# A change to a kernel

A Trainium2 kernel in raw Bass. Each change is traced through the code before it is run; then its result is given, and at the end why.

## The inputs

From the reference program:

~~~python
kernel_name = 'mk_conv_preact_d2_conv_nhwc128_r2_2c2d84'
~~~

The reference program's inputs, by name, type and shape:

~~~text
x: float32 [1, 256, 256, 64]
L0_conv_mask: float32 [1, 256, 256]
L0_conv_ln_in_w: float32 [64]
L0_conv_ln_in_b: float32 [64]
L0_conv_w_ap: float32 [64, 64]
L0_conv_b_ap: float32 [64]
L0_conv_w_ag: float32 [64, 64]
L0_conv_b_ag: float32 [64]
L0_conv_w_bp: float32 [64, 64]
L0_conv_b_bp: float32 [64]
L0_conv_w_bg: float32 [64, 64]
L0_conv_b_bg: float32 [64]
L0_conv_w_g: float32 [64, 64]
L0_conv_b_g: float32 [64]
L0_conv_w_z: float32 [64, 64]
L0_conv_b_z: float32 [64]
L0_conv_ln_out_w: float32 [64]
L0_conv_ln_out_b: float32 [64]
L1_conv_alpha_in: float32 [1]
L1_conv_beta_in: float32 [1]
L1_conv_W_la: float32 [64, 64]
L1_conv_b_la: float32 [64]
L1_conv_W_ga: float32 [64, 64]
L1_conv_b_ga: float32 [64]
L1_conv_W_lb: float32 [64, 64]
L1_conv_b_lb: float32 [64]
L1_conv_W_gb: float32 [64, 64]
L1_conv_b_gb: float32 [64]
L1_conv_alpha_o: float32 [1]
L1_conv_beta_o: float32 [1]
L1_conv_W_go: float32 [64, 64]
L1_conv_b_go: float32 [64]
L1_conv_W_lo: float32 [64, 64]
L1_conv_b_lo: float32 [64]
~~~

## The kernel

This version passes the check below. Parts that the changes do not touch are left out, as marked.

~~~python
import numpy as np
from contextlib import ExitStack
import concourse.bass as bass
from concourse import mybir
ROWS = 256
COLS = 256
CH = 64
P = 128
ROW = 2 * CH
GR = 4
NG = ROWS // GR
BANK = 512
CHUNK = 16
NQ = CH // CHUNK
LOAD_ROWS = 16
LOAD_SLOTS = 4
# ... lines 17 to 21 left out
HG = HR // GR
HS = 4
AHEAD = 4
PR1 = 16
# ... lines 26 to 34 stand in the diff
AP = 2
W_G = NQ * QW
# ... lines 37 to 41 left out
UB = 8
SPLIT_ROWS = ((0, 2, 4, 6), (0, 2, 3, 5, 7))
EPS = 1e-5
Z_SCALE = 2.0 ** 8
# ... lines 46 to 56 stand in the diff
    i32 = mybir.dt.int32
    ALU = mybir.AluOpType
    ACT = mybir.ActivationFunctionType
    ds = bass.ds
    x_tok = x[0].rearrange("r (p q) c -> p r (q c)", q=2)
# ... lines 62 to 67 stand in the diff
        def sb(name, cols, dt=f32):
            return ctx.enter_context(nc.sbuf_tensor(name, [P, cols], dt))
        def sem(name):
            return ctx.enter_context(nc.semaphore(name))
        XT_ALL = sb("XT_ALL", NG * BANK)
        XT = XT_ALL[:, :].rearrange("p (r n) -> p r n", n=P)
        halves = XT_ALL[:, :].bitcast(f16)
        AB = sb("AB", 2 * 2 * CHUNK * ROWS)
        CF = sb("CF", C_N)
# ... lines 77 to 79 left out
        ONES3 = sb("ONES3", P, bf16)
        MS = sb("MS", 2 * BANK)
        S1 = sb("S1", BANK)
        WK = sb("WK", 8 * BANK)
        BIASR = sb("BIASR", W_G, bf16)
        REC = sb("REC", 6 * NG)
        rows_tmp = sb("rows_tmp", 2 * ROWS // 4)
        VEC = sb("VEC", V_N)
        T = sb("T", 36)
        table_tmp = sb("table_tmp", 12)
        PS = ctx.enter_context(nc.psum_tensor("PS", [P, 8, BANK], f32))
        w_hi, w_lo = (EFF[:, 0:E_Z].bitcast(f16)[:, i * E_Z:(i + 1) * E_Z] for i in range(2))
        def half(g, i):
            return halves[:, ds(g * (2 * BANK) + i * BANK, BANK)]
# ... lines 94 to 102 left out
        ones = CF[:, C_ONES:C_ONES + P]
        bias_all = RAW[:, 0:W_Z]
        shift_all = EFF[:, E_Z:E_N]
        xs = AB[:, 0:LOAD_SLOTS * LOAD_ROWS * ROW].rearrange("p (s r m) -> p s r m", s=LOAD_SLOTS, m=ROW)
        at = LOAD_SLOTS * LOAD_ROWS * ROW
        def part(n):
# ... lines 109 to 122 stand in the diff
        lnb_all = part(P)
        diag = part(P)
        out_sq = part(P)
        assert at <= 2 * 2 * CHUNK * ROWS
# ... lines 127 to 129 left out
        kt = AB[:, 0:PS1 * PR1 * P].rearrange("p (s n) -> p s n", s=PS1)
        ob = AB[:, PS1 * PR1 * P:2 * PS1 * PR1 * P].rearrange("p (s n) -> p s n", s=PS1)
# ... lines 132 to 137 stand in the diff
        pn = WK[:, 0:2 * BANK].rearrange("p (s r m) -> p s r m", s=2, m=ROW)
        pt = WK[:, 6 * BANK:8 * BANK].rearrange("p (s n) -> p s n", s=2)
        sg = [WK[:, 4 * BANK:5 * BANK], WK[:, 5 * BANK:6 * BANK], MS[:, 0:BANK], MS[:, BANK:2 * BANK]]
        maskT = MS[:, 0:BANK].rearrange("p (q r) -> p q r", q=2)
        S2 = MS[:, BANK:2 * BANK]
        brow1 = MS[:, 0:W_N]
        spare, spare_bf = rows_tmp[:, :], WK[:, 8 * BANK - P // 2:8 * BANK].bitcast(bf16)
        bias_rest, bias_sum = WK[:, 4 * BANK:4 * BANK + W_G], WK[:, 5 * BANK:5 * BANK + W_G]
        bias_part = WK[:, 6 * BANK:6 * BANK + W_G // 2].bitcast(bf16)
        rstd2 = S1[:, :].rearrange("p (q r) -> p q r", q=2)
        ident_in = sem("ident_in")
        mask_in = sem("mask_in")
# ... lines 150 to 153 left out
        tr_done = sem("tr_done")
        xt_ready = sem("xt_ready")
        bn_done = sem("bn_done")
        mask_tr = sem("mask_tr")
        mask_ready = sem("mask_ready")
        dve_step = sem("dve_step")
        dve_chain = sem("dve_chain")
        s1_done = sem("s1_done")
        small_in = sem("small_in")
        small_out = sem("small_out")
        var_ready = sem("var_ready")
        std_ready = sem("std_ready")
        norm_ready = sem("norm_ready")
        folded = sem("folded")
        hi_done = sem("hi_done")
        lo_done = sem("lo_done")
        lo_done_v = sem("lo_done_v")
# ... lines 171 to 174 left out
        weights_ready = sem("weights_ready")
        mm1_done = sem("mm1_done")
# ... lines 177 to 184 stand in the diff
        msk_done = sem("msk_done")
        msk_done_v = sem("msk_done_v")
# ... lines 187 to 211 left out
        z_done = sem("z_done")
        y_done = sem("y_done")
# ... lines 214 to 220 stand in the diff
                body(i)
            with eng.Fori(peeled, n if last is None else n - 1) as i:
                body(i)
            if last is not None:
# ... lines 225 to 233 stand in the diff
            v = u % 4
            fours = n4 + u // 4
            if v in MASKS_V:
                return msk_done_v, fours * len(MASKS_V) + MASKS_V.index(v) + 1
            return msk_done, fours * MASKS_P + sum(w not in MASKS_V for w in range(v + 1))
        def mask_tile(eng, n4, u):
            rows = maskT[:, :, ds(n4 * (4 * PR) + u * PR, PR)]
            return eng.tensor_tensor(ab[:, :, :, ds(n4 * (4 * PR) + u * PR, PR)], sig[:, u],
                                     rows.unsqueeze(2).to_broadcast([P, 2, 2 * CHUNK, PR]), ALU.mult)
        def reached(eng, semaphore, value):
            if not isinstance(value, int) or value > 0:
                eng.wait_ge(semaphore, value)
        @block.sync
        def _(sp):
            def load_x(row, s):
                for h in range(2):
                    sp.dma_start(xs[:, s, h * LOAD_ROWS // 2:(h + 1) * LOAD_ROWS // 2, :],
                                 x_tok[:, ds(row + h * LOAD_ROWS // 2, LOAD_ROWS // 2), :]).then_inc(xs_in[s], 16)
            sp.dma_start(CF[:, :], consts).then_inc(ident_in, 16)
            load_x(0 * LOAD_ROWS, 0)
            load_x(1 * LOAD_ROWS, 1)
            sp.dma_start(maskn.rearrange("p (h c) -> p h c", h=2),
                         mask[0].rearrange("(h p) c -> p h c", h=2)).then_inc(mask_in, 16)
            load_x(2 * LOAD_ROWS, 2)
            load_x(3 * LOAD_ROWS, 3)
            with sp.Fori(1, ROWS // LOAD_ROWS // LOAD_SLOTS) as t4:
                for s in range(LOAD_SLOTS):
                    row = sp.snap(t4 * (LOAD_SLOTS * LOAD_ROWS) + s * LOAD_ROWS)
# ... lines 262 to 269 stand in the diff
                    sp.dma_start(RAW[:, :], w1).then_inc(raw1_in, 16)
                def store_pair(q, pair):
                    sp.wait_ge(st_ready, q * CHUNK + (2 * pair + 2 + CH * layer))
# ... lines 273 to 293 left out
                def load_rows(row, s):
                    for h in range(2):
                        sp.dma_start(xb[:, s, h * HR // 2:(h + 1) * HR // 2, :],
                                     x_tok[:, ds(row + h * HR // 2, HR // 2), :]).then_inc(xb_in[s], 16)
# ... lines 298 to 300 left out
                if layer == 1:
# ... lines 302 to 309 left out
                    for s in range(2):
                        sp.wait_ge(p_stored[s], 16 * (CH // 4) * 5)
# ... lines 312 to 343 left out
                with sp.Fori(0, NB // 2 - 1) as b2:
                    for s in range(2):
                        for h in range(2):
                            slot = 2 * s + h
# ... lines 348 to 359 left out
        def _(pe):
            def mm(dst, lhsT, rhs, start=True, stop=True):
                return nc.tensor.matmul(dst, lhsT, rhs, start=start, stop=stop)
            pe.wait_ge(ident_in, 16)
            def transpose_loads(t4):
                for s in range(LOAD_SLOTS):
                    for u in range(LG):
# ... lines 367 to 372 left out
                        last.then_inc(tr_done, 1)
# ... lines 374 to 383 left out
            def small(pairs):
                smalls[0] += 1
                pe.wait_ge(small_in, smalls[0])
                for args in pairs:
                    last = mm(*args)
                last.then_inc(small_out, 1)
# ... lines 390 to 392 left out
            pe.wait_ge(consts_in, 16 * N_CONSTS)
# ... lines 394 to 396 left out
            def fold_weights():
                small([(PS[:, 5, 0:W_G], drop, wW[:, 0:W_G], True, False),
                       (PS[:, 5, 0:W_G], lnb_col, RAW[:, 0:W_G], False, False),
                       (PS[:, 5, 0:W_G], bsel, brow0[0:2, 0:W_G], False, True),
                       (PS[:, 6, 0:P], drop, wW[:, W_G:W_Z], True, False),
                       (PS[:, 6, 0:P], lnb_col, RAW[:, W_G:W_Z], False, False),
                       (PS[:, 6, 0:P], bsel, brow0[0:2, W_G:W_Z], False, True),
                       (PS[:, 6, P:2 * P], cm, wW[:, W_Z:W_N]),
                       (PS[:, 6, 2 * P:3 * P], lnb_all, RAW[:, W_Z:W_N], True, False),
# ... lines 406 to 442 stand in the diff
                    dst = bank[:, r * ROW:(r + 1) * ROW]
                    hi, lo = (half(g, i)[:, r * P:(r + 1) * P] for i in range(2))
                    mm(dst, hi, w_hi[:, ds(column, ROW)], True, False)
                    mm(dst, hi, w_lo[:, ds(column, ROW)], False, False)
                    return mm(dst, lo, w_hi[:, ds(column, ROW)], False, True)
# ... lines 448 to 481 left out
                def project_gate(g):
# ... lines 483 to 486 left out
                    else:
# ... lines 488 to 490 left out
                        mm(bank, hi, half(g, 1), False, True).then_inc(gate1_done, 1)
                def chunk(q):
# ... lines 493 to 506 left out
                    for c in range(CHUNK):
                        reached(pe, free, q * CHUNK + (max(c - 3, 0) + CH * layer))
                        for h in range(2):
                            dst = PS[:, 4 + c % 4, h * ROWS:(h + 1) * ROWS]
# ... lines 511 to 518 left out
                if layer == 1:
# ... lines 520 to 522 left out
                    pe.wait_ge(x1split_done, NG)
                pe.wait_ge(folded, layer + 1)
                if layer == 0:
                    pe.wait_ge(lo_done, AHEAD)
# ... lines 527 to 536 stand in the diff
                        add_bias(0, n, False).then_inc(proj_done[1], 1)
                for q in range(NQ):
                    chunk(q)
                if layer == 1:
                    small([(PS[:, 7, 0:1], ones, T[:, 0:1])])
# ... lines 542 to 544 left out
                    for step in range(NG + 2):
                        g = step
                        if g < NG:
# ... lines 548 to 550 left out
                            mm(PS[:, 4 + g % 2, :], EFF[:, E_Z:E_N],
                               kt[:, g // PG1 % PS1, g % PG1 * BANK:(g % PG1 + 1) * BANK]).then_inc(z1_done, 1)
# ... lines 553 to 567 left out
                for step in range(NG + 3):
# ... lines 569 to 590 left out
                    if 0 <= g < NG:
# ... lines 592 to 596 left out
                        else:
                            pe.wait_ge(sg_done, NG)
# ... lines 599 to 604 left out
                pe.wait_ge(y_done, NG)
                pe.wait_ge(pt_ready, NG)
# ... lines 607 to 613 left out
        def _(act):
            def transposed(t4):
                for g in range(LG * LOAD_SLOTS):
                    n = t4 * (LG * LOAD_SLOTS) + g
                    act.wait_ge(tr_done, n + 1)
                    nc.scalar.activation(XT[:, ds(n * GR, GR), :].rearrange("p r n -> p (r n)"), PS[:, g % 4, :],
                                         ACT.Copy).then_inc(xt_ready, 1)
            transposed(0)
            act.wait_ge(mask_tr, 1)
            nc.scalar.activation(maskT.rearrange("p q r -> p (q r)"), PS[:, 7, :], ACT.Copy).then_inc(mask_ready, 1)
# ... lines 624 to 626 left out
            def load_table(function):
                nc.scalar.activation(table_tmp[:, tables[0]:tables[0] + 1], CF[:, C_ONES:C_ONES + 1], function)
                tables[0] += 1
            def root(n, dst, src, ahead=True):
                if ahead:
                    load_table(ACT.Sqrt)
                act.wait_ge(var_ready, n)
# ... lines 634 to 659 stand in the diff
                    for u in us:
                        n = q * NP + (n8 * UB + u)
                        act.wait_ge(proj_done[layer], n + 1)
                        if layer == 0:
                            done = masks_before(q * (NP // 4) + n8 * (UB // 4) - 1, u)
# ... lines 665 to 670 left out
                def chunk(q, last=False):
# ... lines 672 to 678 left out
                    for c in range(CHUNK):
# ... lines 680 to 687 left out
                        if layer == 1:
                            nc.scalar.activation(st1[:, s, c % 2], PS[:, 4 + c % 4, :], ACT.Identity,
                                                 scale=T[:, 29:30]).then_inc(st_ready, 1)
                        else:
# ... lines 692 to 694 left out
                            nc.scalar.activation(sqp, PS[:, 4 + c % 4, :], ACT.Square).then_inc(sqp_ready, 1)
                gates(0, 0, range(AP))
                rounds(act, chunk, NQ, 1, lambda q: chunk(q, last=True))
                if layer == 1:
                    def gate1_steps(g0, ks, evictions):
                        for k in ks:
# ... lines 701 to 703 left out
                            nc.scalar.activation(gate1[:, k % 4], PS[:, k % 4, :], ACT.Sigmoid,
                                                 bias=T[:, 32:33], scale=T[:, 28:29]).then_inc(gate1_ready, 1)
                            if evictions:
                                evict(g - 4, k - 4)
                    def evict(g, k):
# ... lines 709 to 712 left out
                        nc.scalar.activation(ob[:, s, k % PG1 * BANK:(k % PG1 + 1) * BANK], PS[:, 6 + k % 2, :],
                                             ACT.Copy).then_inc(ob_ready, 1)
# ... lines 715 to 730 left out
                def finish_steps(g0, n_steps, lo):
                    for k in range(n_steps):
                        g = g0 + k
                        if lo[0] <= k < lo[1]:
                            act.wait_ge(tb_done, g + 1)
                            reached(act, z_done, g - 1)
                            nc.scalar.activation(pt[:, k % 2], PS[:, 4 + k % 2, :], ACT.Copy).then_inc(pt_ready, 1)
                            ahead = isinstance(g, int) and g < AHEAD
                            act.wait_ge(g_done, g + 1)
                            reached(act, xadd_done, g - 3)
                            nc.scalar.activation(sg[k % 4], PS[:, k if ahead else k % 2, :], ACT.Sigmoid,
                                                 scale=T[:, 22:23]).then_inc(sg_done, 1)
                        if lo[2] <= k < lo[3]:
                            h = g - 4
                            act.wait_ge(x1tr_done, h + 1)
                            act.wait_ge(bn_done, h + (1 + NG))
# ... lines 747 to 750 left out
                with act.Fori(1, NG // 16) as i:
                    finish_steps(i * 16, 16, (0, 16, 0, 16))
                finish_steps(NG, 4, (0, 0, 0, 4))
                root(NT + 3, T[:, 5:6], T[:, 4:5])
                root(NT + 4, T[:, 17:18], T[:, 16:17], ahead=False)
# ... lines 756 to 770 stand in the diff
                        if u not in MASKS_V:
                            pool.wait_ge(prod_done[0], q * NP + (n4 * 4 + (u + 1)))
                            mask_tile(nc.gpsimd, n4, u).then_inc(msk_done, 1)
            pool.wait_ge(weights_ready, 1)
            def finish_steps(g0, n_steps, lo):
                for k in range(n_steps):
                    g = g0 + k
                    if lo[0] <= k < lo[1]:
# ... lines 779 to 785 left out
                        dst = pn[:, k % 2].rearrange("p r (q c e) -> p q c r e", q=2, e=2)
                        rs = rstd2[:, 1, ds(g * GR, GR)].unsqueeze(1).unsqueeze(3)
                        nc.gpsimd.tensor_tensor(dst[:, 1], src[:, 1, :, u * GR:(u + 1) * GR, :],
                                                rs.to_broadcast([P, CH // 2, GR, 2]), ALU.mult).then_inc(pn_done_p, 1)
                    if lo[2] <= k < lo[3]:
                        h, slot, u = g - 3, (k - 3) // HG % HS, (k - 3) % HG
                        if u == 0:
                            pool.wait_ge(xb_in[slot], g0 * 2 + (32 if k >= 3 else 0))
                        pool.wait_ge(y_done, h + 1)
                        rows = xb[:, slot, u * GR:(u + 1) * GR, :].rearrange("p r m -> p (r m)")
                        nc.gpsimd.tensor_tensor(rows, rows, sg[(k + 1) % 4], ALU.add).then_inc(xadd_done, 1)
# ... lines 797 to 805 left out
            def x1_sum(g, k):
                reached(pool, back_done, g - 3)
                nc.gpsimd.tensor_tensor(x1sum[:, k % 4], half(g, 0), half(g, 1), ALU.add).then_inc(x1sum_done, 1)
# ... lines 809 to 814 left out
        def _(dve):
            steps = [0]
            counts = {"small": 0}
            def step(ins):
                steps[0] += 1
                ins.then_inc(dve_step, 1)
                dve.wait_ge(dve_step, steps[0])
# ... lines 822 to 847 left out
            def largest_weight(meanwhile=lambda: None, with_bias=False):
# ... lines 849 to 854 left out
                V.tensor_scalar(diag, ident, col(20), None, ALU.mult).then_inc(small_in, 1)
# ... lines 856 to 870 left out
            def split_weights(done):
                gates = w_hi[:, E_G:E_Z], w_lo[:, E_G:E_Z], wW[:, W_G:W_Z]
                tiles = [gates]
                for t in range(2):
                    rows = slice(t * CH, (t + 1) * CH)
# ... lines 876 to 878 left out
                for hi, lo, w in tiles:
                    ins = V.tensor_copy(hi, w)
                    ins.then_inc(dve_step, 1)
                steps[0] += len(tiles)
                dve.wait_ge(dve_step, steps[0])
                for hi, lo, w in tiles[:-1]:
                    V.tensor_tensor(lo, w, hi, ALU.subtract).then_inc(dve_step, 1)
# ... lines 886 to 888 left out
                done(V.tensor_tensor(lo, w, hi, ALU.subtract))
            step(V.memset(BROW[:, :], 0.0))
            step(V.memset(EFF[:, :], 0.0))
# ... lines 892 to 898 stand in the diff
                    dve.wait_ge(xt_ready, n + 1)
                    V.bn_stats(REC[:, ds(n * 6, 6)], XT[:, ds(n * GR, GR), :].rearrange("p r n -> p (r n)")
                               ).then_inc(bn_done, 1)
            with dve.Fori(0, ROWS // LOAD_ROWS // LOAD_SLOTS) as t4:
                record(t4)
            dve.wait_ge(bn_done, NG)
            group_norm(1)
            dve.wait_ge(consts_in, 16 * N_CONSTS)
            V.tensor_scalar(cs, NCF[:, L_CM:L_CM + P], col(6), None, ALU.mult).then_inc(small_in, 1)
# ... lines 908 to 914 left out
            V.tensor_scalar(lnb_all, ones, VEC[:, V_OB:V_OB + 1], None, ALU.mult).then_inc(small_in, 1)
# ... lines 916 to 925 left out
            step(V.scalar_tensor_tensor(col(24), PS[:, 7, 2 * P:2 * P + 1], float(CH), col(24), ALU.mult, ALU.add))
            step(V.tensor_copy(col(26), PS[:, 6, 3 * P:3 * P + 1]))
            step(V.scalar_tensor_tensor(col(24), col(26), col(26), col(24), ALU.mult, ALU.add))
            V.tensor_scalar(col(24), col(24), 3.0, 1e-20, ALU.mult, ALU.add).then_inc(bound_ready, 1)
            step(V.tensor_scalar(MS[:, 0:BANK], MS[:, 0:BANK], col(22), None, ALU.mult))
# ... lines 931 to 991 stand in the diff
            step(V.tensor_scalar(col(24), col(24), 2.0, None, ALU.mult))
# ... lines 993 to 999 stand in the diff
                        n = q * NP + (n8 * UB + u)
                        dve.wait_ge(sig_done, n + (1 + NQ * NP * layer))
# ... lines 1002 to 1011 left out
                def chunk(q):
                    with dve.Fori(0, NP // UB) as n8:
                        products(q, n8)
                    for c in range(CHUNK):
                        s = (c // 2) % 2
                        dve.wait_ge(st_ready, q * CHUNK + (c + 1 + CH * layer))
                        if layer == 0:
                            reached(dve, acc_done, q * CHUNK + c)
                            V.tensor_tensor(S1[:, :], S1[:, :], st[:, s, :, c % 2], ALU.add).then_inc(s1_done, 1)
                            dve.wait_ge(sqp_ready, q * CHUNK + (c + 1))
                            dve.wait_ge(s1_done, q * CHUNK + (c + 1))
                            V.tensor_tensor(S2, S2, sqp, ALU.add).then_inc(acc_done, 1)
# ... lines 1024 to 1030 stand in the diff
                    rounds(dve, chunk, NQ, 0)
                dve.wait_ge(acc_done, CH * (layer + 1))
                if layer == 0:
# ... lines 1034 to 1036 left out
                    V.tensor_scalar(var, var, 0.0, EPS, ALU.max, ALU.add).then_inc(var_ready, 1)
                    dve.wait_ge(std_ready, NT + 2)
                    def rstd_rows(i):
                        def rows(tile):
# ... lines 1041 to 1047 left out
                else:
                    V.bn_aggr(T[:, 0:2], REC[:, :]).then_inc(small_in, 1)
# ... lines 1050 to 1052 left out
                    V.scalar_tensor_tensor(col(3), col(7), col(7), col(1), ALU.mult, ALU.add).then_inc(small_in, 1)
                    answer()
                    V.tensor_scalar(col(4), PS[:, 7, 2:3], 1.0 / P, EPS, ALU.mult, ALU.add).then_inc(var_ready, 1)
# ... lines 1056 to 1058 left out
                    V.tensor_tensor(col(8), VEC[:, V_BO:V_BO + 1], col(7), ALU.subtract).then_inc(small_in, 1)
# ... lines 1060 to 1062 left out
                    def outputs(g, k):
                        dve.wait_ge(z1_done, g + 1)
                        dve.wait_ge(gate1_ready, g + 1)
                        V.scalar_tensor_tensor(gate1[:, k % 4], PS[:, 4 + k % 2, :], col(34), gate1[:, k % 4],
                                               ALU.add, ALU.mult).then_inc(y1_done, 1)
                        dve.wait_ge(x1sum_done, g + 1)
                        dve.wait_ge(y1_done, g + 1)
                        V.scalar_tensor_tensor(x1sum[:, k % 4], x1sum[:, k % 4], col(24), gate1[:, k % 4],
                                               ALU.mult, ALU.add).then_inc(o_done, 1)
# ... lines 1072 to 1075 left out
                def finish_steps(g0, n_steps, lo):
                    for k in range(n_steps):
                        g = g0 + k
                        if lo[0] <= k < lo[1]:
# ... lines 1080 to 1084 left out
                            dst = pn[:, k % 2].rearrange("p r (q c e) -> p q c r e", q=2, e=2)
                            tile = src[:, 0, :, u * GR:(u + 1) * GR, :]
                            rs = rstd2[:, 0, ds(g * GR, GR)].unsqueeze(1).unsqueeze(3)
                            ins = V.tensor_tensor(dst[:, 0], tile, rs.to_broadcast([P, CH // 2, GR, 2]), ALU.mult)
# ... lines 1089 to 1114 left out
                if layer == 0:
# ... lines 1116 to 1126 left out
                    V.tensor_scalar(col(16), col(7), -1.0, EPS, ALU.mult, ALU.add).then_inc(var_ready, 1)
# ... lines 1128 to 1134 left out
                    largest_weight(lambda: V.tensor_scalar(shift_all, ones, col(8), None, ALU.mult).then_inc(small_in, 1),
# ... lines 1136 to 1155 left out
def shape_constants():
    k = np.arange(P)
    par, c = k // CH, k % CH
    same = (par[:, None] == par[None, :])
    eye = np.eye(P)
    consts = np.zeros((P, C_N))
    consts[:, C_ID:C_ID + P] = eye
    consts[:, C_GM:C_GM + P] = (c[:, None] // 2 == c[None, :] // 2) / 4
    consts[:, C_ONES:C_ONES + P] = 1
    consts[:, C_E0] = c == 0
    consts[:, C_NE0] = c != 0
    consts[:, C_E1] = c == 1
    consts[:, C_E2] = c == 2
# ... lines 1169 to 1187 stand in the diff
    import ml_dtypes
    a = {k: np.asarray(v) for k, v in inputs.items()}
    def weights(gate_a, gate_b, lin_a, lin_b, gate_o, lin_o):
        four = np.stack([gate_a, gate_b, lin_a, lin_b], 1).reshape(CH, 2, 2, NQ, CHUNK)
# ... lines 1192 to 1204 left out
    names1 = [L1 + n for n in ("W_ga", "W_gb", "W_la", "W_lb", "W_go", "W_lo")]
    bias0 = [L0 + n for n in ("b_ag", "b_bg", "b_ap", "b_bp", "b_g", "b_z")]
# ... lines 1207 to 1213 stand in the diff
        "w0": weights(*(a[n] for n in names0)),
        "w1": weights(*(a[n].T for n in names1)),
        "bias0": biases(*(a[n] for n in bias0)),
        "bias1": biases(*(a[n] for n in bias1)),
# ... lines 1218 to 1224 stand in the diff
    args = [nc.dram_tensor(n, v.shape, mybir.dt.from_np(v.dtype), kind="ExternalInput").ap()
            for n, v in arrays.items()]
    out = nc.dram_tensor("out", (1, ROWS, COLS, CH), mybir.dt.float32, kind="ExternalOutput").ap()
    build(nc, *args, out)
    r = run(nc, [arrays], core_ids=[0])
    return r.results[0]["out"]
~~~

## The check

Each version is built for the chip and then run in the instruction-level simulator with its race detector on. The run must end, and the outputs must be finite and agree with the reference within bounds. A version can fail by a data race, a semaphore race, a deadlock, NaN or inf, wrong values, a read of memory that it has not written, or a refusal by the build. The simulator fills memory that was never written with NaN and refuses most reads of bytes that still belong to an earlier tile. The race detector takes semaphore waits and drains, with what follows from them, as order. Queue order serves between TensorE's matmuls and transposes, except in the row-tile case below; on another engine it does not order a compute instruction's write after an earlier compute instruction's read, whatever the distance. It also counts as data races, when nothing orders them, two engines on one PSUM bank and 32-partition quadrant, reads included; two matmuls from different row tiles of one tiling mode into one bank and quadrant; and two Pool instructions in which different Q7 cores both read or both write the same 16 partitions, the cores being counted from each operand's start partition. A wait on an engine's compute instruction covers its earlier compute instructions. Most reads of SBUF or PSUM bytes last written under another tensor's name are refused, padding included.

## Change 1, to the kernel above

~~~diff
--- before.py
+++ after.py
@@ -26,9 +26,11 @@
 PG1 = PR1 // GR
 PS1 = 4
 NB1 = ROWS // PR1
-SPREAD_LAG = 5
-TG = 16
-NT = NG // TG
+QD = 4
+SIZES = (16, 16, 16, 8, 8)
+STARTS = tuple(sum(SIZES[:t]) for t in range(len(SIZES)))
+NT = len(SIZES)
+TAIL = 12
 QW = 4 * CHUNK
 PR = 2 * GR
 NP = ROWS // PR
@@ -46,11 +48,10 @@
 W_TOP = 2.0 ** 13
 X_TOP = 2.0 ** 15
 BIAS_SHARE = 2.0 ** -20
-SEL = 32 * 2 + 2 + 2 * (TG - 1) + 30
 C_ID, C_GM, C_ONES, C_E0, C_NE0, C_E1, C_E2, C_N = 0, 128, 256, 384, 385, 386, 387, 388
 L_CM, L_DROP, L_SEL, L_ECOL, L_BSEL, L_N = 0, 128, 256, 384, 512, 640
 V_LNW, V_LNB, V_OW, V_OB, V_AI, V_BI, V_AO, V_BO, V_N = range(9)
-def build(nc, x, mask, w0, w1, bias0, bias1, vecs, consts, norm_consts, spread, ones3, out):
+def build(nc, x, mask, w0, w1, bias0, bias1, vecs, consts, norm_consts, ones3, out):
     f32 = mybir.dt.float32
     bf16 = mybir.dt.bfloat16
     f16 = mybir.dt.float16
@@ -62,6 +63,7 @@
     out_tok = out[0].rearrange("r (p q) c -> p r (q c)", q=2)
     p_dram = nc.dram_tensor("p_scratch", [P, CH // 2, 2 * ROWS * 2], f32, kind="Internal").ap()
     k_dram = nc.dram_tensor("k_scratch", [2, CH, ROWS, P], f32, kind="Internal").ap()
+    r_dram = nc.dram_tensor("r_scratch", [QD, 2 * NG // QD, BANK], f32, kind="Internal").ap()
     p_blocks = p_dram.rearrange("p c (q r e) -> p (c q) (r e)", q=2, e=2)
     ctx = ExitStack()
     with ctx:
@@ -109,14 +111,14 @@
             nonlocal at
             at += n
             return AB[:, at - n:at]
-        zn = xs.rearrange("p s r m -> p (s r m)")[:, 0:8 * BANK].rearrange("p (s n) -> p s n", s=8)
+        flat = xs.rearrange("p s r m -> p (s r m)")
+        zn = flat[:, 0:4 * BANK].rearrange("p (s n) -> p s n", s=4)
+        sq = flat[:, 4 * BANK:8 * BANK].rearrange("p (s n) -> p s n", s=4)
         NCF = part(L_N)
         maskn = part(2 * COLS)
         brow0 = part(W_N)
-        spread_sb = part(TG * P // 2).bitcast(bf16)
-        sq = part(2 * BANK).rearrange("p (s n) -> p s n", s=2)
+        rb_ab = flat[:, 8 * BANK:16 * BANK].rearrange("p (s n) -> p s n", s=2)
         ve, sd, rt, tmp = (part(BANK) for _ in range(4))
-        parts3 = part(BANK // 2).bitcast(bf16)
         cs = part(P)
         wW = part(W_N)
         lnb_col = part(P)
@@ -132,6 +134,9 @@
         gate1 = WK[:, 0:4 * BANK].rearrange("p (s n) -> p s n", s=4)
         x1sum = WK[:, 4 * BANK:8 * BANK].rearrange("p (s n) -> p s n", s=4)
         st1 = WK[:, 4 * BANK:8 * BANK].rearrange("p (s e n) -> p s e n", s=2, e=2)
+        rb_wk = WK[:, :].rearrange("p (s n) -> p s n", s=2)
+        def scale_quad(k):
+            return rb_wk[:, k % 4] if k % 4 < 2 else rb_ab[:, k % 4 - 2]
         sig = WK[:, 0:4 * BANK].rearrange("p (s q k r) -> p s q k r", s=4, q=2, r=PR)
         st = WK[:, 4 * BANK:8 * BANK].rearrange("p (s n e) -> p s n e", s=2, e=2)
         sqp = WK[:, 2 * BANK:3 * BANK]
@@ -177,8 +182,11 @@
         zc_done = sem("zc_done")
         sq_ready = sem("sq_ready")
         mm2_done = sem("mm2_done")
-        rb_ready = sem("rb_ready")
-        bc_done = sem("bc_done")
+        rows_ready = sem("rows_ready")
+        rows_stored = sem("rows_stored")
+        rb_set = sem("rb_set")
+        rb_in = [sem(f"rb_in{s}") for s in range(4)]
+        hi_done_a = sem("hi_done_a")
         zn_done = sem("zn_done")
         proj_done = [sem(f"proj_done{layer}") for layer in range(2)]
         sig_done = sem("sig_done")
@@ -214,7 +222,7 @@
         xadd_done = sem("xadd_done")
         x1tr_done = sem("x1tr_done")
         x1t_ready = sem("x1t_ready")
-        N_CONSTS = 6
+        N_CONSTS = 5
         block = ctx.enter_context(nc.Block())
         def rounds(eng, body, n, peeled, last=None, done=0):
             for i in range(done, peeled):
@@ -225,9 +233,11 @@
                 last(n - 1)
         def new_x_bank(g):
             return g % 2 + (0 if isinstance(g, int) and g >= NG - 2 else 2)
-        LOWS_V = [u for u in range(TG) if u % 3 == 1]
-        def low_count(u):
-            return NG - TG + sum(v not in LOWS_V for v in range(u + 1))
+        LOWS_V = [n for n in range(NG - TAIL, NG) if n % 3 == 1]
+        def low_done(n):
+            if n in LOWS_V:
+                return lo_done_v, LOWS_V.index(n) + 1
+            return lo_done, n + 1 - sum(m <= n for m in LOWS_V)
         MASKS_V = (1,)
         MASKS_P = 4 - len(MASKS_V)
         def masks_before(n4, u):
@@ -262,8 +272,28 @@
                     sp.wait_ge(tr_done, t4 * (LG * LOAD_SLOTS) + LG * (s + 1 - LOAD_SLOTS))
                     load_x(row, s)
             for dst, src in ((NCF, norm_consts), (VEC[:, :], vecs), (RAW[:, :], w0),
-                             (brow0[0:2, :], bias0), (spread_sb, spread), (ONES3[:, :], ones3)):
+                             (brow0[0:2, :], bias0), (ONES3[:, :], ones3)):
                 sp.dma_start(dst, src).then_inc(consts_in, 16)
+            def store_rows(t):
+                sp.wait_ge(rows_ready, t + 1)
+                k0, k1 = STARTS[t] // QD, (STARTS[t] + SIZES[t]) // QD
+                for j in range(QD):
+                    sp.dma_start(r_dram[j, 2 * k0:2 * k1, :], rt[32 * j:32 * j + 2 * (k1 - k0), :]
+                                 ).then_inc(rows_stored, 16)
+            def load_scales(t):
+                sp.wait_ge(rows_stored, 16 * QD * (t + 1))
+                for k in range(STARTS[t] // QD, (STARTS[t] + SIZES[t]) // QD):
+                    if k < 4:
+                        sp.wait_ge(rb_set, 4)
+                    else:
+                        sp.wait_ge(zn_done, QD * (k - 3))
+                    for q in range(2):
+                        rows = r_dram[:, 2 * k + q, :].unsqueeze(0).to_broadcast([CH - 1, QD, BANK])
+                        dst = scale_quad(k)[q * CH + 1:(q + 1) * CH, :].rearrange("p (j n) -> p j n", j=QD)
+                        sp.dma_start(dst, rows).then_inc(rb_in[k % 4], 16)
+            for t in range(NT):
+                store_rows(t)
+                load_scales(t)
             for layer in range(2):
                 if layer == 0:
                     sp.wait_ge(small_out, 4)
@@ -406,37 +436,30 @@
                        (PS[:, 6, 2 * P:3 * P], ones[0:2, :], brow0[0:2, W_Z:W_N], False, True),
                        (PS[:, 6, 3 * P:3 * P + 1], RAW[:, W_Z:W_N], VEC[:, V_OB:V_OB + 1], True, False),
                        (PS[:, 6, 3 * P:3 * P + 1], brow0[0:2, W_Z:W_N], ones[0:2, 0:1], False, True)])
-            def spread_rstd(t, u):
-                if u == 0:
-                    pe.wait_ge(rb_ready, t + 1)
-                reached(pe, zn_done, t * TG + max(u - 1, 0))
-                mm(PS[:, 5 + u % 2, :], spread_sb[:, u * P:(u + 1) * P], parts3).then_inc(bc_done, 1)
-            def round_(t):
-                spread = 0
-                for u in range(TG + 1):
-                    if u < TG:
-                        reached(pe, sq_ready, t * TG + (u - 3))
-                        mm(PS[:, u % 4, :], cs, XT[:, ds(t * (TG * GR) + u * GR, GR), :].rearrange("p r n -> p (r n)")
-                           ).then_inc(mm1_done, 1)
-                    if u >= 1:
-                        v = u - 1
-                        pe.wait_ge(sq_ready, t * TG + (v + 1))
-                        if v == 0:
-                            reached(pe, var_ready, t + 1)
-                        s0 = L_SEL + 30 - 2 * v
-                        mm(PS[0:96, 4, :], NCF[:, s0:s0 + 96], sq[:, v % 2], v == 0, v == TG - 1).then_inc(mm2_done, 1)
-                    if isinstance(t, int) and t == 0:
-                        if u == SPREAD_LAG:
-                            fold_weights()
-                        if u == 2 * SPREAD_LAG:
-                            small([(PS[:, 7, P:2 * P], ones, diag),
-                                   (PS[:, 7, 2 * P:2 * P + 1], out_sq, ones[:, 0:1])])
-                    elif SPREAD_LAG <= u < TG:
-                        for _ in range(1 if (u - SPREAD_LAG) % 2 or u == TG - 1 else 2):
-                            spread_rstd(t - 1, spread)
-                            spread += 1
-                assert spread in (0, TG)
-            rounds(pe, round_, NT, 2)
+            def centre(n):
+                reached(pe, sq_ready, n - 3)
+                mm(PS[:, n % 4, :], cs, XT[:, n * GR:(n + 1) * GR, :].rearrange("p r n -> p (r n)")).then_inc(mm1_done, 1)
+            def variances(t, a):
+                if a == 0 and t == 1:
+                    pe.wait_ge(folded, 1)
+                elif a == 0 and t > 1:
+                    pe.wait_ge(var_ready, t)
+                s0 = L_SEL + 30 - 2 * a
+                for j in range(QD):
+                    n = STARTS[t] + QD * a + j
+                    pe.wait_ge(sq_ready, n + 1)
+                    nc.tensor.matmul(PS[32 * j:32 * j + 32, 4 + t % 2, :], NCF[:, s0:s0 + 32], sq[:, n % 4],
+                                     start=a == 0, stop=a == SIZES[t] // QD - 1).then_inc(mm2_done, 1)
+            quads = [(t, a) for t in range(NT) for a in range(SIZES[t] // QD)]
+            for k, (t, a) in enumerate(quads):
+                for j in range(QD):
+                    centre(QD * k + j)
+                if k == 1:
+                    fold_weights()
+                if k == 2:
+                    small([(PS[:, 7, P:2 * P], ones, diag),
+                           (PS[:, 7, 2 * P:2 * P + 1], out_sq, ones[:, 0:1])])
+                variances(t, a)
             for layer in range(2):
                 free = sqp_ready if layer == 0 else st_ready
                 def rows_times(bank, g, r, column):
@@ -527,10 +550,8 @@
                 for n in range(AP):
                     project(0, n, bias=False)
                 if layer == 0:
-                    for u in range(TG):
-                        spread_rstd(NT - 1, u)
-                    pe.wait_ge(lo_done, low_count(TG - 1))
-                    pe.wait_ge(lo_done_v, len(LOWS_V))
+                    for n in (NG - 2, NG - 1):
+                        pe.wait_ge(*low_done(n))
                 else:
                     pe.wait_ge(biases_ready, 1)
                     for n in range(AP):
@@ -634,26 +655,28 @@
                 nc.scalar.activation(dst, src, ACT.Sqrt).then_inc(std_ready, 1)
             root(1, T[:, 5:6], T[:, 4:5])
             act.wait_ge(norm_ready, 1)
-            def centred(t, last=False):
-                for u in range(TG):
-                    n = t * TG + u
+            def centred(t):
+                for u in range(SIZES[t]):
+                    n = STARTS[t] + u
                     act.wait_ge(mm1_done, n + 1)
-                    nc.scalar.activation(XT[:, ds(n * GR, GR), :].rearrange("p r n -> p (r n)"), PS[:, u % 4, :],
+                    nc.scalar.activation(XT[:, n * GR:(n + 1) * GR, :].rearrange("p r n -> p (r n)"), PS[:, n % 4, :],
                                          ACT.Identity, bias=T[:, 15:16], scale=CF[:, C_NE0:C_NE0 + 1]
                                          ).then_inc(zc_done, 1)
-                    reached(act, mm2_done, n - 1)
-                    nc.scalar.activation(sq[:, u % 2], PS[:, u % 4, :], ACT.Square, bias=T[:, 14:15]
+                    reached(act, mm2_done, n - 3)
+                    nc.scalar.activation(sq[:, n % 4], PS[:, n % 4, :], ACT.Square, bias=T[:, 14:15]
                                          ).then_inc(sq_ready, 1)
-                if isinstance(t, int) and t == 0:
+                if t == 0:
                     act.wait_ge(bound_ready, 1)
                     nc.scalar.activation(T[:, 23:24], T[:, 24:25], ACT.Sqrt).then_inc(bound_root, 1)
-                root(t + 2, sd[0:96, :], ve[0:96, :], ahead=last)
-            rounds(act, centred, NT, 1, lambda t: centred(t, last=True))
+                act.wait_ge(var_ready, t + 2)
+                nc.scalar.activation(sd, ve, ACT.Sqrt, scale=1.0 / Z_SCALE ** 2).then_inc(std_ready, 1)
+            load_table(ACT.Sqrt)
+            for t in range(NT):
+                centred(t)
             load_table(ACT.Sigmoid)
-            for u in range(TG):
-                n = NG - TG + u
+            for n in range(NG - TAIL, NG):
                 act.wait_ge(zn_done, n + 1)
-                nc.scalar.activation(half(n, 0), zn[:, u % 8], ACT.Copy).then_inc(hi_done, 1)
+                nc.scalar.activation(half(n, 0), zn[:, n % 4], ACT.Copy).then_inc(hi_done_a, 1)
             for layer in range(2):
                 base = NQ * NG * layer
                 def gates(q, n8, us):
@@ -756,15 +779,21 @@
                 load_table(ACT.Sigmoid)
         @block.gpsimd
         def _(pool):
-            def low(n, u):
-                pool.wait_ge(hi_done, n + 1)
-                nc.gpsimd.tensor_tensor(half(n, 1), zn[:, u % 8], half(n, 0), ALU.subtract).then_inc(lo_done, 1)
-            with pool.Fori(0, (NG - TG) // 8) as t:
-                for u in range(8):
-                    low(t * 8 + u, u)
-            for u in range(TG):
-                if u not in LOWS_V:
-                    low(NG - TG + u, u)
+            def low(n, slot):
+                nc.gpsimd.tensor_tensor(half(n, 1), zn[:, slot], half(n, 0), ALU.subtract).then_inc(lo_done, 1)
+            for tile in (rb_wk, rb_ab):
+                for q in range(2):
+                    if tile is rb_ab and q == 0:
+                        pool.wait_ge(tr_done, NG)
+                    nc.gpsimd.memset(tile[q * CH:q * CH + 1, :, :], Z_SCALE).then_inc(rb_set, 1)
+            with pool.Fori(0, (NG - TAIL) // 4) as t:
+                for u in range(4):
+                    pool.wait_ge(hi_done, t * 4 + (u + 1))
+                    low(t * 4 + u, u)
+            for n in range(NG - TAIL, NG):
+                if n not in LOWS_V:
+                    pool.wait_ge(hi_done_a, n + 1 - (NG - TAIL))
+                    low(n, n % 4)
             with pool.Fori(0, NQ) as q:
                 with pool.Fori(0, NP // 4) as n4:
                     for u in range(4):
@@ -892,7 +921,6 @@
             step(V.memset(S1[:, :], 0.0))
             step(V.memset(S2, 0.0))
             step(V.memset(col(30), 0.0))
-            step(V.memset(parts3[96:P, :], 1.0))
             def record(t4):
                 for g in range(LG * LOAD_SLOTS):
                     n = t4 * (LG * LOAD_SLOTS) + g
@@ -931,61 +959,35 @@
             step(V.tensor_scalar(w_all, w_all, col(21), W_TOP, ALU.mult, ALU.mult))
             split_weights(step)
             split3(BROW[:, :], PS[:, 6, 2 * P:3 * P], lambda ins: final(ins, folded, 1))
-            def normalise(t, last=False):
-                dve.wait_ge(mm2_done, t * TG + TG)
-                V.tensor_scalar(ve[0:96, :], PS[0:96, 4, :], EPS, None, ALU.add).then_inc(var_ready, 1)
+            def row_scales(t):
+                dve.wait_ge(mm2_done, STARTS[t] + SIZES[t])
+                V.tensor_scalar(ve, PS[:, 4 + t % 2, :], EPS, None, ALU.add).then_inc(var_ready, 1)
                 dve.wait_ge(std_ready, t + 2)
-                r, w = rt[0:96, :], tmp[0:96, :]
-                chain(t, V.reciprocal(r, sd[0:96, :]))
-                chain(t, V.scalar_tensor_tensor(w, r, -0.5, r, ALU.mult, ALU.mult))
-                chain(t, V.tensor_tensor(w, w, ve[0:96, :], ALU.mult))
-                chain(t, V.scalar_tensor_tensor(r, w, 1.5, r, ALU.add, ALU.mult))
-                reached(dve, bc_done, t * TG)
-                chain(t, V.tensor_copy(parts3[0:96, :], r))
-                chain(t, V.tensor_tensor(r, r, parts3[0:96, :], ALU.subtract))
-                chain(t, V.tensor_copy(parts3[32:64, :], r[32:64, :]))
-                chain(t, V.tensor_copy(parts3[64:96, :], r[64:96, :]))
-                chain(t, V.tensor_tensor(r[64:96, :], r[64:96, :], parts3[64:96, :], ALU.subtract))
-                V.tensor_copy(parts3[64:96, :], r[64:96, :]).then_inc(rb_ready, 1)
-                for u in range(TG):
-                    n = t * TG + u
-                    dve.wait_ge(bc_done, n + 1)
-                    if last and u >= 8:
-                        if u - 8 in LOWS_V:
-                            dve.wait_ge(lo_done_v, LOWS_V.index(u - 8) + 1)
-                        else:
-                            dve.wait_ge(lo_done, low_count(u - 8))
-                    else:
-                        reached(dve, lo_done, n - 7)
-                    V.tensor_tensor(zn[:, u % 8], XT[:, ds(n * GR, GR), :].rearrange("p r n -> p (r n)"),
-                                    PS[:, 5 + u % 2, :], ALU.mult).then_inc(zn_done, 1)
-                    if not last:
-                        if u > 0:
-                            high(n - 1, (u - 1) % 8)
-                    elif u - 2 in LOWS_V:
-                        low(u - 2)
-                if not last:
-                    high(t * TG + TG - 1, (TG - 1) % 8)
-                else:
-                    assert LOWS_V[-1] < TG - 2
-            def low(u):
-                n = NG - TG + u
-                dve.wait_ge(hi_done, n + 1)
-                V.tensor_tensor(half(n, 1), zn[:, u % 8], half(n, 0), ALU.subtract).then_inc(lo_done_v, 1)
-            def high(n, slot):
+                reached(dve, rows_stored, 16 * QD * t)
+                step(V.reciprocal(rt, sd))
+                step(V.scalar_tensor_tensor(tmp, rt, -0.5 / Z_SCALE ** 2, rt, ALU.mult, ALU.mult))
+                step(V.tensor_tensor(tmp, tmp, ve, ALU.mult))
+                V.scalar_tensor_tensor(rt, tmp, 1.5, rt, ALU.add, ALU.mult).then_inc(rows_ready, 1)
+            def normalise(n):
+                k = n // QD
+                if n % QD == 0:
+                    dve.wait_ge(rb_in[k % 4], 32 * (k // 4 + 1))
+                if n >= 4:
+                    dve.wait_ge(*low_done(n - 4))
+                dve.wait_ge(zc_done, n + 1)
+                V.tensor_tensor(zn[:, n % 4], XT[:, n * GR:(n + 1) * GR, :].rearrange("p r n -> p (r n)"),
+                                scale_quad(k)[:, n % QD * BANK:(n % QD + 1) * BANK], ALU.mult).then_inc(zn_done, 1)
+                if 0 < n <= NG - TAIL:
+                    high(n - 1)
+                if n - 2 in LOWS_V:
+                    low(n - 2)
+            def high(n):
                 dve.wait_ge(zn_done, n + 1)
-                V.tensor_copy(half(n, 0), zn[:, slot]).then_inc(hi_done, 1)
-            CHAIN = 9
-            made = [0]
-            def chain(t, ins):
-                made[0] += 1
-                ins.then_inc(dve_chain, 1)
-                dve.wait_ge(dve_chain, t * CHAIN + made[0])
-            def normalise_round(t, last=False):
-                made[0] = 0
-                normalise(t, last)
-                assert made[0] == CHAIN
-            normalise_round(0)
+                V.tensor_tensor(half(n, 0), zn[:, n % 4], zn[:, n % 4], ALU.max).then_inc(hi_done, 1)
+            def low(n):
+                dve.wait_ge(hi_done_a, n + 1 - (NG - TAIL))
+                V.tensor_tensor(half(n, 1), zn[:, n % 4], half(n, 0), ALU.subtract).then_inc(lo_done_v, 1)
+            row_scales(0)
             dve.wait_ge(bound_root, 1)
             step(V.tensor_scalar(col(26), col(23), 1.0 / X_TOP, None, ALU.mult))
             step(power_of_two(col(24), col(26)))
@@ -993,7 +995,13 @@
             step(V.reciprocal(col(26), col(24)))
             step(V.tensor_scalar(col(26), col(26), 1.25, None, ALU.mult))
             step(power_of_two(col(25), col(26)))
-            rounds(dve, normalise_round, NT, 1, lambda t: normalise_round(t, last=True), done=1)
+            for t in range(1, NT):
+                for n in range(max(STARTS[t - 1] - QD, 0), STARTS[t] - QD):
+                    normalise(n)
+                row_scales(t)
+            for n in range(STARTS[NT - 1] - QD, NG):
+                normalise(n)
+            assert LOWS_V[-1] < NG - 2
             for layer in range(2):
                 def products(q, n8):
                     for u in range(UB):
@@ -1024,7 +1032,8 @@
                         else:
                             V.bn_stats(REC[:, ds((q * CHUNK + c) * 6, 6)], st1[:, s, c % 2]).then_inc(acc_done, 1)
                 if layer == 0:
-                    dve.wait_ge(lo_done, low_count(TG - 1))
+                    for n in (NG - 2, NG - 1):
+                        dve.wait_ge(*low_done(n))
                     dve.wait_ge(lo_done_v, len(LOWS_V))
                     rounds(dve, chunk, NQ, 1)
                 else:
@@ -1169,19 +1178,12 @@
     norm = np.zeros((P, L_N))
     norm[:, L_CM:L_CM + P] = eye - same / CH
     norm[:, L_DROP:L_DROP + P] = (eye - (same & (c[:, None] == 0))) * (c[None, :] != 0)
-    for part in range(3):
-        norm[k, L_SEL + 30 + 32 * part + par] = 1 / CH
+    norm[k, L_SEL + 30 + par] = 1 / CH
     norm[k, L_ECOL + CH * par] = 1
     norm[0, L_BSEL] = 1
     norm[1, L_BSEL + CH] = 1
-    spread = np.zeros((P, TG, P))
-    for part in range(3):
-        for u in range(TG):
-            for q in range(2):
-                spread[32 * part + 2 * u + q, u, (par == q) & (c != 0)] = Z_SCALE
-    spread[96, :, c == 0] = Z_SCALE
     ones3 = np.ones((P, P))
-    return consts, norm, spread.reshape(P, TG * P), ones3
+    return consts, norm, ones3
 def kernel(**inputs):
     import concourse.bacc as bacc
     from concourse.bass_utils import run_bass_kernel_spmd as run
@@ -1207,7 +1209,7 @@
     bias1 = [L1 + n for n in ("b_ga", "b_gb", "b_la", "b_lb", "b_go", "b_lo")]
     vecs = [np.concatenate([a[L0 + n]] * 2) for n in ("ln_in_w", "ln_in_b", "ln_out_w", "ln_out_b")]
     vecs += [np.repeat(a[L1 + n], P) for n in ("alpha_in", "beta_in", "alpha_o", "beta_o")]
-    consts, norm, spread, ones3 = shape_constants()
+    consts, norm, ones3 = shape_constants()
     arrays = {
         "x": np.ascontiguousarray(a["x"]),
         "mask": np.ascontiguousarray(a[L0 + "mask"]),
@@ -1218,7 +1220,6 @@
         "vecs": np.ascontiguousarray(np.stack(vecs, 1)),
         "consts": consts.astype(np.float32),
         "norm_consts": norm.astype(np.float32),
-        "spread": spread.astype(ml_dtypes.bfloat16),
         "ones3": ones3.astype(ml_dtypes.bfloat16),
     }
     nc = bacc.Bacc("TRN2", target_bir_lowering=False, num_devices=1, dynamic_dma_scratch_size=64)
~~~

### Trace

1. Hunks, in order.
   - Constants: QD=4, SIZES (16,16,16,8,8), STARTS (0,16,32,48,56), NT=5, TAIL=12. SEL and `spread` go.
   - `r_dram` [4,32,512] is new.
   - `zn` shrinks to 4 slots (flat banks 0-3). `sq` takes flat banks 4-7 and `rb_ab` flat banks 8-15. `rb_wk` is all of WK.
   - Semaphores: rows_ready, rows_stored, rb_set, rb_in[4] and hi_done_a replace rb_ready and bc_done. N_CONSTS=5.
   - `low_done(n)` replaces low_count.
   - SP gains `store_rows` and `load_scales`.
   - PE gets `centre` (banks 0-3) and `variances` (bank 4+t%2, quadrant j).
   - ACT: `centred` is unrolled, the sqrt is scaled, and the tail highs move to hi_done_a.
   - Pool: four memsets of rows 0 and 64, then the lows.
   - DVE: `row_scales`, `normalise`, `high`, `low`.
   - Host: `spread` is dropped.

2. Constants and inputs. The SP list holds NCF, VEC, RAW, brow0 and ONES3, five DMAs, which matches N_CONSTS=5. The argument order in `build` ends consts, norm_consts, ones3, as in the dict. SIZES sum to 64 = NG.

3. Variance matmuls. `s0 = L_SEL+30-2a` and the ones sit in columns L_SEL+30+par, so output row 2a+par is hit. With a ≤ 3 the slice stays inside 128..256. Output starts are 0, 32, 64 and 96 with M=32, so each quadrant is fully written. Does `start` of j=1 destroy j=0's sum? The Trainium skill's PSUM page says the cleared region is the bank times the written quadrants, so the four groups stay independent. Contraction is the full 128, so there is one row tile.

4. Bank reuse. Centre n writes bank n%4 after sq_ready n-3, so both ACT reads of n-4 are done. Bank 5 at t=1 waits `folded`, after fold_weights' results are consumed. Bank 4 at t=2 waits var_ready 2: root gave 1 and row_scales(0) gives 2. t=3 waits 3 and t=4 waits 4. Each names the previous reader of that bank.

5. `sq` slots. ACT writes sq[n%4] after mm2_done n-3, so the matmul on n-4 is complete. At n=16, PE can issue centres 16-19 (centre 19 needs sq_ready 16), then waits for folded and sq_ready 17. ACT reaches n=16 after var_ready 2, which needs mm2_done 16, already issued. No cycle there.

6. Scale arithmetic. sd = sqrt(ve)/256 and rt = 256/sqrt(ve). tmp = rt·(-0.5/65536)·rt·ve = -0.5, so the Newton step keeps 256/sqrt(ve). Rows 0 and 64 hold 256, which is what the old `spread[96]` row times the ones gave.

7. Store and load. t=0: rt[32j:32j+8] goes to r_dram[j,0:8], four DMAs and rows_stored 64. Load k=0 waits 64 and rb_set 4, then fills partitions 1-63 and 65-127 of slot 0, rb_in[0]=32. DVE waits 32·(k//4+1), so k=4 needs 64. Reuse at k=4 waits zn_done 4, k=7 waits 16, k=15 waits 48. Each equals the end of quad k-4. Sharing rb_in[s] across rounds is safe: the next pair is issued after DVE consumed the previous one.

8. Deadlock over the interleave? DVE does 0-11, row_scales(1), 12-27, row_scales(2), 28-43, row_scales(3), 44-51, row_scales(4), 52-63. load_scales(1) needs zn_done 16 at k=7, met at n=15, before n=16 needs k=4; k=4 itself needs zn_done 4. row_scales(2) needs mm2_done 48, which depends only on ACT and var_ready 3. At n=48, k=12 belongs to t=3 and needs zn_done 36. The order runs through.

9. `rt`, `tmp`, `ve`, `sd`. Rewriting rt in round t waits rows_stored 64t, so the stores have read it. SP waited rows_ready first, so the last instruction of the previous round is also done, tmp included. ACT rewrites sd after var_ready t+2, which DVE gives after its reciprocal step.

10. `zn` reuse and the halves. Normalise n waits low_done(n-4). Pool's low waits hi_done, so the high has read too. LOWS_V = 52, 55, 58, 61. Low 52 is issued at n=54 and needed at n=56; low 61 comes at n=63. Pool makes 52+8=60 increments, and low_done(63) = 64-4 = 60. Overwriting XT group n through half(n,·) follows zn_done n+1 in every path.

11. Overlay of xs. `rb_ab` memsets wait tr_done 64. `sq` writes follow mm1, after the transposes on PE. Pool memsets start at partition 64, so core 0 writes there where core 4 does in `low`; low(0) waits hi_done, which follows zn_done, rb_in and rb_set 4, so these are ordered.

12. WK afterwards. ACT writes `sig` only after its own waits up to zn_done 64, so every read of rb_wk is over.

13. WK beforehand. The first Pool instructions, `nc.gpsimd.memset(tile[q*CH:q*CH+1, :, :], Z_SCALE)` on rb_wk, carry no wait. WK also holds `spare_bf = WK[:, 8*BANK - P//2:8*BANK].bitcast(bf16)`, a 128-wide bf16 scratch: slot 1, j=3, last 64 columns. Does anything write it in the window? DVE runs `split3(BROW[:, :], PS[:, 6, 2*P:3*P], ...)` just before row_scales(0). Its source is 128 wide, exactly the width of `spare` and `spare_bf`. The body of split3 is left out, so its use of this scratch is an inference.

14. Order if it does. DVE waits on nothing from Pool before split3; rb_set is waited on by SP alone, for the later loads. The DMAs into partitions 1-63 and 65-127 come after rows_ready, hence after split3, and are safe. They never rewrite rows 0 and 64. A split3 write on either row would therefore be an unordered write against the memset, and in the usual order it would leave stale bf16 bits where 256 should stand for k=1, n=7.

15. Weighing. Semaphore counts, PSUM banks and slot reuse close. The remaining danger is the unwaited memset of WK against the DVE scratch in its tail. The printed alias and matching width make the clash probable, though the body is unseen. It would be met first as a data race, with wrong values behind it. The forecast is a data race, held with moderate confidence.

Verdict before the run: it fails with a data race (chance of passing: 42 in 100).

### Result

The version failed with a data race.

~~~text
RaceCondition: Single-core race (core 0)
WRITE(WK) without proper synchronization with prior op WRITE(WK) which is Pool instruction #5, but this WRITE is only synchronized with Pool instructions through #4.
Prior Instruction I-17447 :  PL Memset out=[dt.float32@WK_set:[[4096, 1], [1, 4096]]] mode=Const constant=1132462080  update:S[rb_set]++1
Current Instruction I-18465 : DVE TensorCopy wait:S[dve_step]>=39 out=[dt.bfloat16@WK_set+8064:[[8192, 128], [1, 128]]] in=[dt.float32@PS_set+3328:[[4096, 128], [1, 128]]]  update:S[dve_step]++1
~~~

## Trying a fix

Steps 13 and 14 found this fault. Pool instruction #5 is the unwaited `rb_wk` memset of partition 0. The DVE TensorCopy I-18465 writes WK from bf16 element 8064, which is `spare_bf`, reading PS at 3328, which is `split3`'s bank 6 source. The memsets need `folded` at 1, which covers the whole split on both rows.

~~~diff
--- before.py
+++ after.py
@@ -782,4 +782,5 @@
             def low(n, slot):
                 nc.gpsimd.tensor_tensor(half(n, 1), zn[:, slot], half(n, 0), ALU.subtract).then_inc(lo_done, 1)
+            pool.wait_ge(folded, 1)
             for tile in (rb_wk, rb_ab):
                 for q in range(2):
~~~

The wait puts all four memsets after the DVE work up to the end of `split3(BROW...)`, and no Pool result is needed before that point, so no cycle forms: SP asks for `rb_set` only after `rows_ready`. The second `folded` increment comes far later. What remains is that `final` and `split3` are unseen, and that the first race may have hidden another. A pass is likely. Chance of passing: 80 in 100.

The patched version passed the check.

The run confirms that ordering the memsets after the fold clears the race. The patched version was not run on a chip. The wait cures the fault. It holds the `rb_ab` pair too, which this race does not touch, but that pair comes after the `rb_wk` pair on Pool in any case. It gives up the memsets' overlap with the fold. By the printed lines a wait on `rows_ready` at 1 would also serve. That `folded` covers all of `split3` rests on left-out lines.

## Why change 1 failed

The rule is the check's own: only semaphore waits and drains, with what follows from them, order two engines, so a memset with no wait on or before it is unordered against a DVE write of its bytes when DVE, too, has waited on nothing from Pool before that write, directly or through another engine. Before the change the scales came through PSUM by `spread_rstd`, and no printed Pool write reached WK that early.

A chip could give wrong values. The Trainium skill's overview says the engines run in parallel and synchronize only through semaphores. If the copy lands last, the scale DMAs, which skip rows 0 and 64, leave stray bits there for n = 7, 23, 39 and 55. If the memset lands between the copy and a later read of the scratch, it destroys `split3`'s scratch in row 0. The message lists the copy after the memset, and the run stopped at the race, so no run shows either result.

The trace in hindsight. The forecast was right. Three details are wrong, though none changes it. Step 3 puts the selector slice inside columns 128..256; `L_SEL` is 256, so with a ≤ 3 the slice lies in 280..318, inside 256..384. Step 4 says that `root` gave `var_ready` 1; `root` waits on `var_ready` and increments `std_ready`. Step 14 names only k = 1, n = 7 for the stale bits; nothing resets rows 0 and 64 of that slot, so k = 5, 9 and 13 would read them too.

Steps 13 and 14 decided it: the unwaited memset against `spare_bf`, and the missing order. Both rested on a guess about `split3`, which step 13 said; the message settles that the copy writes WK's tail. It names the row 0 memset alone; the row 64 one, which has no wait either, is likely exposed to the same copy. The message agrees with step 14's "usual order" in the simulator, but the stale bits that it forecasts were not observed. The patched version keeps the scale path of steps 3 to 11, and its pass agrees with their conclusions in the simulator.

To carry over. When a buffer gets a new early writer on another engine, list every alias of its bytes, scratch views in its tail included, and find the wait or drain, or what follows from them, that orders each access against that write.
